# A change to a kernel

A Trainium2 kernel in raw Bass. Each change is traced through the code before it is run; then its result is given, and at the end why.

## The inputs

From the reference program:

~~~python
kernel_name = 'mk_audio_tower_d1_tok_audfeat512_r4_f71301'
~~~

The reference program's inputs, by name, type and shape:

~~~text
x: float32 [64, 750, 64]
L0_tok_weight: float32 [128, 192]
L0_tok_bias: float32 [1, 128]
L0_attn_f_in_proj: float32 [512, 128]
L0_attn_f_conv_w: float32 [256, 4]
L0_attn_f_conv_b: float32 [256]
L0_attn_f_x_proj: float32 [40, 256]
L0_attn_f_dt_w: float32 [256, 8]
L0_attn_f_dt_b: float32 [256]
L0_attn_f_A_log: float32 [256, 16]
L0_attn_f_Dv: float32 [256]
L0_attn_f_out_proj: float32 [128, 256]
L0_attn_b_in_proj: float32 [512, 128]
L0_attn_b_conv_w: float32 [256, 4]
L0_attn_b_conv_b: float32 [256]
L0_attn_b_x_proj: float32 [40, 256]
L0_attn_b_dt_w: float32 [256, 8]
L0_attn_b_dt_b: float32 [256]
L0_attn_b_A_log: float32 [256, 16]
L0_attn_b_Dv: float32 [256]
L0_attn_b_out_proj: float32 [128, 256]
L0_attn_ln_g: float32 [128]
L0_attn_ln_b: float32 [128]
L0_ffn_W: float32 [7, 160, 160]
L0_ffn_b: float32 [7, 160]
~~~

## The kernel

This version passes the check below. Parts that the changes do not touch are left out, as marked.

~~~python
from contextlib import ExitStack
import concourse.bass as bass
from concourse import mybir
F32 = mybir.dt.float32
BF16 = mybir.dt.bfloat16
ALU = mybir.AluOpType
ACT = mybir.ActivationFunctionType
SEQS, T, DM = 64, 250, 128
K2 = 96
DI, NS, RANK = 256, 16, 8
TAPS = 4
SC = 2
TC = SC * T
NCH = SEQS // SC
PHASES = 2 * NCH
TP, NT = 125, 4
PAD = TAPS - 1
TW = T + 2 * PAD
# ... lines 19 to 44 stand in the diff
    found = []
    for r in sorted(table):
        for phase, at in ((m, k), (m + 1, k - UNITS)):
            done = 0
            for step, count in table[r]:
                if step == at and phase < PHASES:
                    found += [(phase, r, n) for n in range(done, done + count)]
                done += count
    return found
# ... lines 54 to 64 left out
def w_count(table, m, r):
    return m * len(table) + sorted(table).index(r) + 1
def b_products(n):
    m, k = divmod(n, UNITS)
# ... lines 69 to 90 stand in the diff
    return JOB[j] % 2
def filled_at(*j):
    return JOB[j] + 1
def drained_at(*j):
    return JOB[j] // 2 + 1
def audio_tower_kernel(nc, x_t, tok_w, tok_b, dirs, ln_g, ln_b, eye, eye3, minus_eye, out):
    with ExitStack() as ctx:
        def sb(name, shape, dt=F32):
            return ctx.enter_context(nc.sbuf_tensor(name, shape, dt))
        def sem(name):
            return ctx.enter_context(nc.semaphore(name))
        tokw = sb("tokw", [K2 + 1, 2, DM])
        lng = sb("lng", [TP, DM])
        lnb = sb("lnb", [TP, DM])
        ident = sb("ident", [128, 128])
        eyes = sb("eyes", [K2, 32])
# ... lines 107 to 113 stand in the diff
        dtw = sb("dtw", [XR, 2, DI])
        dtb = sb("dtb", [128, 2, 2])
        a_neg = sb("a_neg", [128, 2, 2, NS])
        dskip = sb("dskip", [128, 2, 2])
        skipw = sb("skipw", [128, 2, 2, 128])
# ... lines 119 to 127 stand in the diff
        minus_mean = sb("minus_mean", [TP, 3, NT])
        vareps = sb("vareps", [TP, 3, NT])
        rstd = sb("rstd", [TP, 3, NT])
        shift = sb("shift", [TP, 3, NT])
        gain = sb("gain", [TP, NT])
        xc = [sb(f"xc{j}", [128, 2, TC]) for j in range(3)]
        gate = [sb(f"gate{j}", [128, 2, TC]) for j in range(3)]
        delta = [sb(f"delta{j}", [128, 2, TC]) for j in range(2)]
        u = [sb(f"u{j}", [128, 2, TC]) for j in range(2)]
        ut = [sb(f"ut{j}", [TP, NT, DI]) for j in range(2)]
        bt = [sb(f"bt{j}", [TP, NT, NS]) for j in range(2)]
        w = [sb(f"w{j}", [TP, 2, NT, DI]) for j in range(WRING)]
        parts = [sb(f"parts{j}", [K2, TC], BF16) for j in range(2)]
        c_all = sb("c_all", [128, CRING, 2, TC])
        cwb = c_all[:].rearrange("p j n t -> p (j n t)")[:, 0:2 * TAPS * DI].rearrange("p (d k e) -> p d k e", d=2, k=TAPS)
# ... lines 143 to 150 stand in the diff
        g_ps = [ctx.enter_context(nc.psum_tensor(f"g_ps{j}", [128, 2 * BANK], F32)) for j in range(2)]
        y_ps = [ctx.enter_context(nc.psum_tensor(f"y_ps{j}", [128, BANK], F32)) for j in range(2)]
        m_ps = [ctx.enter_context(nc.psum_tensor(f"m_ps{j}", [128, BANK], F32)) for j in range(2)]
        loaded = sem("loaded")
        setup_dve = sem("setup_dve")
        setup_act = sem("setup_act")
        setup_pool = sem("setup_pool")
        x_loaded = sem("x_loaded")
        c_written = sem("c_written")
        c_ready = [sem(f"c_ready{j}") for j in range(CRING)]
        job_filled = sem("job_filled")
        drained = [sem(f"drained{j}") for j in range(2)]
        ln_step = [sem(f"ln_step{n}") for n in range(3)]
# ... lines 164 to 170 stand in the diff
        b_filled = sem("b_filled")
        dbx_ready = sem("dbx_ready")
        da_ready = sem("da_ready")
        scanned = sem("scanned")
        hc_ready = sem("hc_ready")
        summed = sem("summed")
        yt_ready = sem("yt_ready")
        s_ready = sem("s_ready")
        q_ready = sem("q_ready")
        h1_step = sem("h1_step")
        h1_ready = sem("h1_ready")
        out_ready = sem("out_ready")
        out_stored = sem("out_stored")
# ... lines 184 to 198 stand in the diff
        def _(sp):
            sp.dma_start(xin[0:K2], x_v[0]).then_inc(x_loaded, 16)
            for dst, src in loads:
                sp.dma_start(dst, src).then_inc(loaded, 16)
            def fetch(c):
                sp.wait_ge(job_filled, filled_at("tokens", c - 1, 0))
                sp.dma_start(xin[0:K2], x_v[c]).then_inc(x_loaded, 16)
# ... lines 206 to 208 left out
            def write_c(m):
                wait_drained(sp, "xproj", m, 0)
                if m > 1:
                    sp.wait_ge(hc_ready, UNITS * (m - 1))
                sp.dma_start(c_rows[m % 2], dbl[NS:2 * NS, :]).then_inc(c_written, 16)
            def spread_c(pair):
                m, r = divmod(pair, PAIRS)
                if r == 0:
                    sp.wait_ge(c_written, 16 * (m + 1))
                if pair >= CRING:
                    sp.wait_ge(hc_ready, 2 * (pair - CRING) + 2)
                rows = c_rows[m % 2][2 * r:2 * r + 2, :]
# ... lines 221 to 226 stand in the diff
            for m in range(PHASES):
                i, d = divmod(m, 2)
                for k in range(UNITS):
                    if k == STORE and d == 1 and i > 0:
                        store(i - 1)
                    if k == XPROJ + 1 and m + 1 < PHASES:
                        write_c(m + 1)
# ... lines 234 to 241 stand in the diff
        def _(pe):
            pe.wait_ge(loaded, LOADED)
            def bank(*j):
                if JOB[j] >= 2:
                    pe.wait_ge(drained[bank_of(*j)], drained_at(*j) - 1)
                return m_ps[bank_of(*j)]
            def turned(dst, src, rows, first=True, last=True):
                return pe.matmul(dst, src, ident[0:rows, 0:rows], start=first, stop=last, is_transpose=True,
                                 skip_group_check=True)
            def tokens(c):
                pe.wait_ge(x_loaded, 16 * (c + 1))
                m = bank("tokens", c, 0)
                for j in range(NT):
                    for half_k in range(2):
                        rows = K2 + half_k
                        mm = pe.matmul(m[0:TP, j * DM:(j + 1) * DM], xin[0:rows, half_k, j * TP:(j + 1) * TP],
                                       tokw[0:rows, half_k, :], start=half_k == 0, stop=half_k == 1)
                mm.then_inc(job_filled, 1)
            def turn(c):
                pe.wait_ge(z_ready, c + 1)
                m = bank("turn", c, 0)
                for j in range(NT):
                    mm = pe.transpose(m[:, j * TP:(j + 1) * TP], z[c % 3][:, j, :], ident[0:TP, 0:TP])
                mm.then_inc(job_filled, 1)
            def columns(m):
                return m[:, 0:TC].rearrange("p (s t) -> p s t", s=SC)
            def conv(p, db, part):
                d = p % 2
                if part == 0:
                    wait_drained(pe, "turn", p // 2, 0)
                m = bank("conv", p, db)
                for k in range(2 * part, 2 * part + 2):
                    moving = zt[:, :, k:k + T] if d == 0 else zt[:, :, TW - 1 - k:TW - 1 - k - T:-1]
                    mm = pe.matmul(columns(m), convw[d][:, k, db * 128:(db + 1) * 128], moving,
                                   start=k == 0, stop=k == TAPS - 1)
                if part == 1:
                    mm.then_inc(job_filled, 1)
            def gates(p, db):
# ... lines 280 to 286 stand in the diff
                for db in range(2):
                    wait_drained(pe, "conv", p, db)
                    mm = pe.matmul(m[0:XR, 0:TC], xpw[:, p % 2, db, :], xc[p % 3][:, db, :],
                                   start=db == 0, stop=db == 1)
                mm.then_inc(job_filled, 1)
            def split(p, n):
                m = bank("split", p, n)
                pe.matmul(m[0:K2, 0:TC], minus[:, n - 1, :], parts[p % 2][:], start=False, stop=True,
                          skip_group_check=True).then_inc(job_filled, 1)
            def dt_proj(p, db):
                wait_drained(pe, "xproj", p, 0)
                m = bank("dt", p, db)
                pe.matmul(m[:, 0:TC], dtw[DT0:XR, p % 2, db * 128:(db + 1) * 128], dbl[DT0:XR, :],
                          start=True, stop=True).then_inc(job_filled, 1)
            def turn_b(p):
                wait_drained(pe, "xproj", p, 0)
                m = bank("bt", p, 0)
                for j in range(NT):
                    mm = turned(m[0:TP, j * NS:(j + 1) * NS], dbl[0:NS, j * TP:(j + 1) * TP], NS)
                mm.then_inc(job_filled, 1)
            def turn_u(p, db):
                pe.wait_ge(u_ready, 2 * p + db + 1)
                m = bank("ut", p, db)
                for j in range(NT):
                    mm = turned(m[0:TP, j * 128:(j + 1) * 128], u[p % 2][:, db, j * TP:(j + 1) * TP], 128)
                mm.then_inc(job_filled, 1)
            def y_back(p, db):
                m = bank("y", p, db)
                pe.matmul(m[:, 0:TC], skipw[:, p % 2, db, :], xc[p % 3][:, db, :], start=True, stop=False,
                          skip_group_check=True)
                pe.wait_ge(yt_ready, 2 * p + db + 1)
                for j in range(NT):
                    mm = turned(m[:, j * TP:(j + 1) * TP], yts[db][:, j * 128:(j + 1) * 128], TP, first=False,
                                last=j == NT - 1)
                mm.then_inc(job_filled, 1)
            def out_proj(c, part):
                for n in range(4):
                    wait_drained(pe, "y", 2 * c + n // 2, n % 2)
                m = bank("tail", c, part)
                for j in range(2):
                    at = (2 * part + j) * TP
                    for n in range(4):
                        mm = pe.matmul(m[0:TP, j * DM:(j + 1) * DM], yg[n // 2][:, n % 2, at:at + TP],
                                       outw[:, n // 2, n % 2, :], start=n == 0, stop=n == 3)
                mm.then_inc(job_filled, 1)
            def fill_g(n):
                p, k = divmod(n, UNITS)
                r, db = divmod(k, 2)
                if n >= 2:
                    pe.wait_ge(scanned, n - 1)
                g = g_ps[n % 2]
                if r in TURNED:
                    if r in W_ACT:
                        pe.wait_ge(w_act, w_count(W_ACT, p, r))
                    else:
                        pe.wait_ge(w_pool, w_count(W_POOL, p, r))
# ... lines 343 to 362 stand in the diff
                r, db = divmod(k, 2)
                if r == 0 and p > 0:
                    pe.wait_ge(yt_ready, 2 * (p - 1) + db + 1)
# ... lines 366 to 372 stand in the diff
            tokens(0)
            turn(0)
            for db in range(2):
                conv(0, db, 0)
                conv(0, db, 1)
# ... lines 378 to 390 stand in the diff
                front, more = m + 1 < PHASES, d == 0 and i + 1 < NCH
                for k in range(UNITS):
# ... lines 393 to 400 stand in the diff
                        if k == GATES:
                            gates(m + 1, 0)
# ... lines 403 to 429 stand in the diff
                add_up(n)
            y_back(PHASES - 1, 0)
            y_back(PHASES - 1, 1)
            out_proj(NCH - 1, 0)
            out_proj(NCH - 1, 1)
        @block.scalar
        def _(act):
            act.wait_ge(loaded, LOADED)
            act.activation(a_neg[:], a_neg[:], ACT.Exp).then_inc(setup_act, 1)
            def bank(*j):
# ... lines 440 to 456 stand in the diff
                m = bank("turn", c, 0)
                act.activation(zt[:, :, PAD:PAD + T], m[:, 0:TC].rearrange("p (s t) -> p s t", s=SC),
                               ACT.Copy).then_inc(drained[bank_of("turn", c, 0)], 1)
            def silus(p):
# ... lines 461 to 464 left out
                for db in range(2):
                    m = bank("conv", p, db)
                    act.activation(xc[p % 3][:, db, :], m[:, 0:TC], ACT.Silu,
                                   bias=convb[:, d, db:db + 1]).then_inc(drained[bank_of("conv", p, db)], 1)
            def gates(p, db):
# ... lines 470 to 472 left out
                act.activation(gate[p % 3][:, db, :], m[:, 0:TC],
                               ACT.Silu).then_inc(drained[bank_of("gate", p, db)], 1)
            def xproj(p):
                if p > 0:
                    act.wait_ge(job_filled, filled_at("bt", p - 1, 0))
                    act.wait_ge(c_written, 16 * p)
                if p > 1:
                    act.wait_ge(b_filled, UNITS * (p - 1))
                m = bank("xproj", p, 0)
                act.activation(dbl[:], m[0:XR, 0:TC], ACT.Copy)
                act.activation(parts[p % 2][:], m[0:K2, 0:TC],
                               ACT.Copy).then_inc(drained[bank_of("xproj", p, 0)], 1)
            def split(p, n):
                m = bank("split", p, n)
                act.activation(parts[p % 2][:], m[0:K2, 0:TC], ACT.Copy).then_inc(drained[bank_of("split", p, n)], 1)
            def softplus(p, db):
# ... lines 489 to 491 left out
                act.activation(delta[p % 2][:, db, :], m[:, 0:TC], ACT.Softplus,
                               bias=dtb[:, p % 2, db:db + 1]).then_inc(drained[bank_of("dt", p, db)], 1)
            def bt_copy(p):
                if p > 1 and W_POOL:
                    act.wait_ge(w_pool, len(W_POOL) * (p - 1))
                m = bank("bt", p, 0)
                act.activation(bt[p % 2][:].rearrange("p j n -> p (j n)"), m[0:TP, 0:NT * NS],
                               ACT.Copy).then_inc(drained[bank_of("bt", p, 0)], 1)
# ... lines 500 to 504 left out
            def make_w(p, r, n):
                e, j = divmod(n, NT)
                if n == 0:
                    wait_drained(act, "bt", p, 0)
                    wait_drained(act, "ut", p, 1)
                    if w_index(p, r) >= WRING:
                        q, v = divmod(w_index(p, r) - WRING, len(TURNED))
                        act.wait_ge(b_filled, UNITS * q + 2 * TURNED[v] + 2)
                op = act.activation(w[w_index(p, r) % WRING][:, e, j, :], ut[p % 2][:, j, :], ACT.Copy,
                                    scale=bt[p % 2][:, j, 2 * r + e:2 * r + e + 1])
                if n == 2 * NT - 1:
                    op.then_inc(w_act, 1)
            def yt_copy(p, db):
                act.wait_ge(summed, UNITS * p + UNITS - 1 + db)
                if p > 0:
                    act.wait_ge(job_filled, filled_at("y", p - 1, db))
                act.activation(yts[db][:], y_ps[db][0:TP, :], ACT.Copy).then_inc(yt_ready, 1)
            def out_half(c, part):
                if c > 0:
                    act.wait_ge(out_ready, c)
                m = bank("tail", c, part)
                act.activation(s[:, 2 * part:2 * part + 2, :].rearrange("p j n -> p (j n)"), m[0:TP, 0:2 * DM],
                               ACT.Copy, scale=0.5).then_inc(drained[bank_of("tail", c, part)], 1)
# ... lines 528 to 544 left out
            def decay(n):
                p, k = divmod(n, UNITS)
                r, db = divmod(k, 2)
                if r == 0:
                    wait_drained(act, "dt", p, db)
                if n >= RING:
# ... lines 551 to 557 stand in the diff
            tokens(0)
            norm_z(0)
            zt_copy(0)
            silus(0)
# ... lines 562 to 578 stand in the diff
                i, d = divmod(m, 2)
                front, more = m + 1 < PHASES, d == 0 and i + 1 < NCH
                for k in range(UNITS):
# ... lines 582 to 593 stand in the diff
                            gates(m + 1, 0)
                            gates(m + 1, 1)
# ... lines 596 to 623 stand in the diff
                        if k == NORM_OUT:
                            norm_out(i - 1)
            yt_copy(PHASES - 1, 0)
            yt_copy(PHASES - 1, 1)
            out_half(NCH - 1, 0)
            out_half(NCH - 1, 1)
# ... lines 630 to 632 left out
        def _(pool):
            pool.memset(half[:], -0.5).then_inc(setup_pool, 1)
            pool.wait_ge(loaded, LOADED)
            def spread(row):
                return row[:].unsqueeze(1).broadcast_to([TP, NT, DM])
            def power(n, c):
                pool.wait_ge(ln_step[n], 2 * c + 2)
                pool.tensor_scalar(minus_mean[:, n, :], meanvar[:, n, :, 0], -1.0, None, ALU.mult)
                pool.tensor_scalar(vareps[:, n, :], meanvar[:, n, :, 1], EPS, None, ALU.add).then_inc(ln_pow[n], 1)
                pool.wait_ge(ln_pow[n], 2 * c + 1)
                pool.tensor_tensor(rstd[:, n, :], vareps[:, n, :], half[:], ALU.pow).then_inc(ln_pow[n], 1)
                pool.wait_ge(ln_pow[n], 2 * c + 2)
                if n == 2:
# ... lines 646 to 654 stand in the diff
                    pool.wait_ge(dbx_ready, b_products(UNITS * (p - 1) - 1))
                    pool.wait_ge(job_filled, filled_at("ut", p - 2, db))
                pool.tensor_tensor(u[p % 2][:, db, :], delta[p % 2][:, db, :], xc[p % 3][:, db, :],
                                   ALU.mult).then_inc(u_ready, 1)
            def make_w(p, r, n):
                e, j = divmod(n, NT)
                if n == 0:
                    wait_drained(pool, "bt", p, 0)
                    wait_drained(pool, "ut", p, 0)
                    wait_drained(pool, "ut", p, 1)
                    if w_index(p, r) >= WRING:
                        q, v = divmod(w_index(p, r) - WRING, len(TURNED))
                        pool.wait_ge(b_filled, UNITS * q + 2 * TURNED[v] + 2)
                op = pool.tensor_scalar(w[w_index(p, r) % WRING][:, e, j, :], ut[p % 2][:, j, :],
                                        bt[p % 2][:, j, 2 * r + e:2 * r + e + 1], None, ALU.mult)
                if n == 2 * NT - 1:
                    op.then_inc(w_pool, 1)
            def times_c(n):
# ... lines 673 to 680 stand in the diff
                pool.tensor_tensor(s[:], s[:], z[c % 3][:], ALU.add).then_inc(s_ready, 1)
# ... lines 682 to 692 stand in the diff
                make_w(*op)
            for m in range(PHASES):
                i, d = divmod(m, 2)
                front, more = m + 1 < PHASES, d == 0 and i + 1 < NCH
                for k in range(UNITS):
# ... lines 698 to 700 left out
                    for op in w_ops(W_POOL, m, k):
                        make_w(*op)
                    if front and k == U0:
# ... lines 704 to 717 stand in the diff
                        if d == 1 and k == POW_OUT:
                            power(2, i - 1)
            times_c(TOTAL - 1)
            add_z(NCH - 1)
            power(1, NCH - 1)
            residual(NCH - 1)
            power(2, NCH - 1)
        @block.vector
        def _(dve):
# ... lines 727 to 739 stand in the diff
                                      ALU.mult).then_inc(setup_dve, 1)
            dve.wait_ge(setup_act, 1)
            dve.tensor_scalar(a_neg[:], a_neg[:], -1.0, None, ALU.mult).then_inc(setup_dve, 1)
            def statistics(n, src, c):
                for j in range(NT):
                    op = dve.bn_stats(stats[:, n, j, :], src[:, j, :])
                op.then_inc(ln_step[n], 1)
                dve.wait_ge(ln_step[n], 2 * c + 1)
                for j in range(NT):
                    op = dve.bn_aggr(meanvar[:, n, j, :], stats[:, n, j, :])
                op.then_inc(ln_step[n], 1)
            def times_b(n):
                p, k = divmod(n, UNITS)
# ... lines 753 to 759 stand in the diff
                p, k = divmod(n, UNITS)
                dve.wait_ge(da_ready, n + 1)
                if n >= HRING:
                    dve.wait_ge(summed, n - (HRING - 1))
                if k // 2 in TURNED:
# ... lines 765 to 773 stand in the diff
                dve.wait_ge(job_filled, filled_at("y", p, db))
                if p > 1:
                    dve.wait_ge(job_filled, filled_at("tail", p // 2 - 1, 1))
                dst = yg[d][:, db, :].rearrange("p (s t) -> p s t", s=SC)
                dst = dst if d == 0 else dst[:, :, ::-1]
                y = m_ps[bank_of("y", p, db)][:, 0:TC]
                dve.tensor_tensor(dst, gate[p % 3][:, db, :].rearrange("p (s t) -> p s t", s=SC),
# ... lines 781 to 802 stand in the diff
                        statistics(1, s, i - 1)
                    if i > 0 and d == 1 and k == STATS_OUT:
                        dve.wait_ge(h1_ready, i)
# ... lines 806 to 810 left out
            for n, ready in ((1, s_ready), (2, h1_ready)):
                dve.wait_ge(ready, NCH)
                dve.wait_ge((q_ready, out_ready)[n - 1], NCH - 1)
                statistics(n, s, NCH - 1)
def kernel(x, L0_tok_weight, L0_tok_bias, L0_attn_ln_g, L0_attn_ln_b, L0_ffn_W, L0_ffn_b, **attn):
# ... lines 816 to 825 left out
    tokens = np.asarray(x).reshape(SEQS * T, 2 * K2)
# ... lines 827 to 851 left out
~~~

## The check

Each version is built for the chip and then run in the instruction-level simulator with its race detector on. The run must end, and the outputs must be finite and agree with the reference within bounds. A version can fail by a data race, a semaphore race, a deadlock, NaN or inf, wrong values, a read of memory that it has not written, or a refusal by the build. The simulator fills memory that was never written with NaN and refuses most reads of bytes that still belong to an earlier tile.

## Change 1, to the kernel above

~~~diff
--- before.py
+++ after.py
@@ -19,26 +19,25 @@
 PAIRS = NS // 2
 UNITS = 2 * PAIRS
 TOTAL = PHASES * UNITS
-UC = 2 * TC
-RING = 4
-HRING = 6
+RING = 5
+HRING = 5
 CRING = 3
-WRING = 2
+WRING = 3
 XR = 3 * 2 * NS + RANK
 DT0 = 3 * 2 * NS
 BANK = 512
-EDGE = BANK
+UC = BANK + TC
 EPS = 1e-5
 EXP_SET = 6
 SOFTPLUS_SET = 24
-DA_AHEAD = 2
+DA_AHEAD = 3
 LAG = 3
-CONV, GATES, XPROJ, SPLIT1, SPLIT2, U0, U1, Y_BACK, BT, UT0, UT1 = 0, 4, 5, 6, 7, 7, 8, 8, 9, 10, 11
-TOKENS, TAIL_AT, TURN = 0, 12, 13
-STATS_Z, TAKE_H0, POW_Z, NORM_Z = 2, 3, 5, 8
-ADD_Z, STATS_Q, POW_Q, NORM_Q = 13, 14, 15, 1
-RESIDUAL, STATS_OUT, POW_OUT, NORM_OUT, STORE = 3, 5, 6, 8, 10
-W_ACT = {1: [(-3, 2), (-2, 2), (-1, 2), (0, 2)], 3: [(1, 2), (2, 2), (3, 2), (5, 2)], 5: [(6, 2), (7, 2), (8, 2), (9, 2)], 7: [(9, 2), (10, 2), (11, 2), (12, 2)]}
+CONV, GATES, XPROJ, BT, SPLIT1, Y0, SPLIT2, Y1, DT, U0, U1, UT0, UT1 = 0, 4, 5, 6, 6, 6, 7, 8, 9, 11, 12, 13, 14
+TURN, TAIL0, TAIL1, TOKENS = 10, 11, 14, 15
+STATS_Z, POW_Z, NORM_Z = 1, 3, 8
+ADD_Z, STATS_Q, POW_Q, NORM_Q = 0, 1, 3, 5
+RESIDUAL, STATS_OUT, POW_OUT, NORM_OUT, STORE = 6, 8, 9, 11, 12
+W_ACT = {2: [(-2, 4), (-1, 4)], 4: [(0, 2), (1, 2), (2, 2), (3, 2)], 6: [(6, 3), (7, 3), (8, 2)], 7: [(10, 2), (11, 3), (12, 3)]}
 W_POOL = {}
 TURNED = sorted(list(W_ACT) + list(W_POOL))
 def w_ops(table, m, k):
@@ -69,22 +68,22 @@
     here = [j for j in range(k + 1) if j // 2 not in TURNED]
     return m * 2 * (PAIRS - len(TURNED)) + len(here)
 def front_jobs(m):
-    return ([("conv", m, 0), ("conv", m, 1), ("gate", m, 0), ("gate", m, 1), ("xproj", m, 0),
-             ("dt", m, 0), ("split", m, 1), ("dt", m, 1), ("split", m, 2)],
-            [("bt", m, 0), ("ut", m, 0), ("ut", m, 1)])
+    ends = [("y", m - 2, 0), ("y", m - 2, 1), ("dt", m, 0)] if m > 1 else [("dt", m, 0)]
+    return ([("conv", m, 0), ("conv", m, 1), ("gate", m, 0), ("gate", m, 1), ("xproj", m, 0), ("bt", m, 0),
+             ("split", m, 1), ends[0], ("split", m, 2), *ends[1:], ("dt", m, 1)],
+            [("ut", m, 0), ("ut", m, 1)])
 def all_jobs():
-    early, late_ones = front_jobs(0)
-    jobs = [("tokens", 0, 0), ("turn", 0, 0)] + early + late_ones
+    early, ends = front_jobs(0)
+    jobs = [("tokens", 0, 0), ("turn", 0, 0)] + early + ends + [("tokens", 1, 0)]
     for m in range(PHASES):
         i, d = divmod(m, 2)
-        early, late_ones = front_jobs(m + 1) if m + 1 < PHASES else ([], [])
-        more = d == 0 and i + 1 < NCH
-        jobs += [("tokens", i + 1, 0)] if more else []
+        early, ends = front_jobs(m + 1) if m + 1 < PHASES else ([("y", m - 1, 0), ("y", m - 1, 1)], [])
         jobs += early
-        jobs += [("y", m - 1, 0), ("y", m - 1, 1)] if m > 0 else []
-        jobs += late_ones
-        jobs += [("tail", i - 1, 0), ("tail", i - 1, 1)] if d == 0 and i > 0 else []
-        jobs += [("turn", i + 1, 0)] if more else []
+        jobs += [("turn", i + 1, 0)] if d == 0 and i + 1 < NCH else []
+        jobs += [("tail", i - 1, 0)] if d == 0 and i > 0 else []
+        jobs += ends
+        jobs += [("tail", i - 1, 1)] if d == 0 and i > 0 else []
+        jobs += [("tokens", i + 2, 0)] if d == 1 and i + 2 < NCH else []
     return jobs + [("y", PHASES - 1, 0), ("y", PHASES - 1, 1), ("tail", NCH - 1, 0), ("tail", NCH - 1, 1)]
 JOB = {j: n for n, j in enumerate(all_jobs())}
 def bank_of(*j):
@@ -107,7 +106,7 @@
         minus32 = sb("minus32", [K2, 2, K2])
         pick = sb("pick", [K2, NS, 128], BF16)
         minus = sb("minus", [K2, 2, K2], BF16)
-        inw = [sb(f"inw{d}", [128, 2 * DI]) for d in range(2)]
+        inw = [sb(f"inw{d}", [128, DI]) for d in range(2)]
         convw = [sb(f"convw{d}", [128, TAPS, DI]) for d in range(2)]
         convb = sb("convb", [128, 2, 2])
         xpw = sb("xpw", [128, 2, 2, XR])
@@ -119,9 +118,8 @@
         outw = sb("outw", [128, 2, 2, DM])
         half = sb("half", [TP, NT])
         xin = sb("xin", [K2 + 1, 2, TC])
-        h0 = sb("h0", [TP, NT, DM])
+        h0 = [sb(f"h0{j}", [TP, NT, DM]) for j in range(3)]
         z = [sb(f"z{j}", [TP, NT, DM]) for j in range(3)]
-        h0b = [sb(f"h0b{j}", [TP, NT, DM]) for j in range(3)]
         zt = sb("zt", [128, SC, TW])
         stats = sb("stats", [TP, 3, NT, 6])
         meanvar = sb("meanvar", [TP, 3, NT, 2])
@@ -143,8 +141,8 @@
         yts = [sb(f"yts{db}", [TP, NT * 128]) for db in range(2)]
         yg = [sb(f"yg{d}", [128, 2, TC]) for d in range(2)]
         dbl = sb("dbl", [XR, TC])
-        da = [sb(f"da{j}", [128, 2, SC, T]) for j in range(RING)]
-        h = [sb(f"hc{j}", [128, 2, TC]) for j in range(HRING)]
+        da = [sb(f"da{j}", [128, UC]) for j in range(RING)]
+        h = [sb(f"hc{j}", [128, 2 * BANK]) for j in range(HRING)]
         s = sb("s", [TP, NT, DM])
         out_sb = sb("out_sb", [TP, NT, DM])
         c_rows = [nc.dram_tensor(f"c_rows{j}", (NS, TC), F32, kind="Internal").ap() for j in range(2)]
@@ -164,7 +162,6 @@
         ln_pow = [sem(f"ln_pow{n}") for n in range(3)]
         ln_ready = [sem(f"ln_ready{n}") for n in range(3)]
         z_ready = sem("z_ready")
-        h0b_taken = sem("h0b_taken")
         u_ready = sem("u_ready")
         w_act = sem("w_act")
         w_pool = sem("w_pool")
@@ -184,15 +181,20 @@
         block = ctx.enter_context(nc.Block())
         out_v = out.rearrange("(c j p) n -> c p j n", j=NT, p=TP)
         x_v = x_t.rearrange("h p (c t) -> c p h t", t=TC)
+        xiw = [h[d][:, 0:DI] for d in range(2)]
         loads = [(tokw[0:K2], tok_w.rearrange("h p n -> p h n")), (tokw[K2:K2 + 1, 1, :], tok_b),
                  (lng[:], ln_g.partition_broadcast(TP)), (lnb[:], ln_b.partition_broadcast(TP)),
                  (ident[:], eye), (eyes[:], eye3), (minus32[:], minus_eye)]
         for d, (in_w, conv_w, conv_b, xproj_w, dt_w, dt_b, a_log, d_skip, out_w) in enumerate(dirs):
-            loads += [(inw[d][:], in_w), (cwb[:, d], conv_w.partition_broadcast(128)), (convb[:, d], conv_b),
+            loads += [(xiw[d], in_w[:, 0:DI]), (inw[d][:], in_w[:, DI:2 * DI]), (cwb[:, d], conv_w.partition_broadcast(128)), (convb[:, d], conv_b),
                       (xpw[:, d], xproj_w), (dtw[DT0:XR, d], dt_w), (dtb[:, d], dt_b), (a_neg[:, d], a_log),
                       (dskip[:, d], d_skip), (outw[:, d], out_w)]
         LOADED = 16 * len(loads)
-        SETUP_DVE = 1 + RING + 1 + 2 + 2 * TAPS + 1 + 4
+        SETUP_DVE = 1 + RING + 2 + 1 + 2 + 2 * TAPS + 1 + 4
+        def states(tile):
+            return tile[:, 0:TC], tile[:, BANK:UC]
+        def paired(tile):
+            return tile[:, 0:2 * BANK].rearrange("p (n t) -> p n t", n=2)[:, :, 0:TC]
         def wait_drained(eng, *j):
             eng.wait_ge(drained[bank_of(*j)], drained_at(*j))
         @block.sync
@@ -221,6 +223,7 @@
                 sp.dma_start(c_all[:, pair % CRING], rows.partition_broadcast(128)).then_inc(c_ready[pair % CRING], 16)
             fetch(1)
             write_c(0)
+            fetch(2)
             sp.wait_ge(setup_dve, SETUP_DVE)
             for pair in range(CRING):
                 spread_c(pair)
@@ -234,8 +237,8 @@
                     pair = (UNITS * m + k - 3) // 2 + CRING
                     if k % 2 == 1 and CRING <= pair < PHASES * PAIRS:
                         spread_c(pair)
-                    if k == TOKENS + 2 and d == 0 and i + 2 < NCH:
-                        fetch(i + 2)
+                    if k == UNITS - 1 and d == 1 and i + 3 < NCH:
+                        fetch(i + 3)
             store(NCH - 1)
             sp.wait_ge(out_stored, 16 * NCH)
         @block.tensor
@@ -280,7 +283,7 @@
                 d = p % 2
                 m = bank("gate", p, db)
                 moving = zt[:, :, PAD:PAD + T] if d == 0 else zt[:, :, PAD + T - 1:PAD - 1:-1]
-                pe.matmul(columns(m), inw[d][:, DI + db * 128:DI + (db + 1) * 128], moving,
+                pe.matmul(columns(m), inw[d][:, db * 128:(db + 1) * 128], moving,
                           start=True, stop=True).then_inc(job_filled, 1)
             def xproj(p):
                 m = bank("xproj", p, 0)
@@ -343,20 +346,14 @@
                     src = w[w_index(p, r) % WRING]
                     for e in range(2):
                         for j in range(NT):
-                            at = e * TC + j * TP
-                            cut = EDGE - at if at < EDGE < at + TP else TP
-                            tile = src[:, e, j, db * 128:(db + 1) * 128]
-                            for c0, c1 in ((0, cut), (cut, TP)) if cut < TP else ((0, TP),):
-                                mm = pe.matmul(g[:, at + c0:at + c1], tile, ident[0:TP, c0:c1], start=True, stop=True,
-                                               is_transpose=cut == TP, skip_group_check=True)
+                            at = e * BANK + j * TP
+                            mm = turned(g[:, at:at + TP], src[:, e, j, db * 128:(db + 1) * 128], TP)
                     mm.then_inc(b_filled, 1)
                 else:
                     if k <= 1:
                         wait_drained(pe, "split", p, 2)
                     pe.matmul(g[:, 0:TC], pick[:, 2 * r, :], parts[p % 2][:], start=True, stop=True)
-                    pe.matmul(g[:, TC:EDGE], pick[:, 2 * r + 1, :], parts[p % 2][:, 0:EDGE - TC],
-                              start=True, stop=True)
-                    pe.matmul(g[:, EDGE:UC], pick[:, 2 * r + 1, :], parts[p % 2][:, EDGE - TC:TC],
+                    pe.matmul(g[:, BANK:UC], pick[:, 2 * r + 1, :], parts[p % 2][:],
                               start=True, stop=True).then_inc(b_filled, 1)
             def add_up(n):
                 p, k = divmod(n, UNITS)
@@ -366,7 +363,7 @@
                 pe.wait_ge(hc_ready, n + 1)
                 for e in range(2):
                     for j in range(NT):
-                        mm = turned(y_ps[db][0:TP, j * 128:(j + 1) * 128], h[n % HRING][:, e, j * TP:(j + 1) * TP], 128,
+                        mm = turned(y_ps[db][0:TP, j * 128:(j + 1) * 128], states(h[n % HRING])[e][:, j * TP:(j + 1) * TP], 128,
                                     first=r == 0 and e == 0 and j == 0, last=r == PAIRS - 1 and e == 1)
                 mm.then_inc(summed, 1)
             pe.wait_ge(setup_dve, SETUP_DVE)
@@ -378,13 +375,14 @@
             gates(0, 0)
             gates(0, 1)
             xproj(0)
+            turn_b(0)
+            split(0, 1)
             dt_proj(0, 0)
-            split(0, 1)
+            split(0, 2)
             dt_proj(0, 1)
-            split(0, 2)
-            turn_b(0)
             turn_u(0, 0)
             turn_u(0, 1)
+            tokens(1)
             fill_g(0)
             for m in range(PHASES):
                 i, d = divmod(m, 2)
@@ -393,8 +391,6 @@
                     n = UNITS * m + k
                     if n + 1 < TOTAL:
                         fill_g(n + 1)
-                    if more and k == TOKENS:
-                        tokens(i + 1)
                     if front:
                         if CONV <= k < CONV + 4:
                             conv(m + 1, (k - CONV) // 2, (k - CONV) % 2)
@@ -403,27 +399,35 @@
                             gates(m + 1, 1)
                         if k == XPROJ:
                             xproj(m + 1)
-                        if k == SPLIT1:
-                            dt_proj(m + 1, 0)
-                            split(m + 1, 1)
-                            dt_proj(m + 1, 1)
-                        if k == SPLIT2:
-                            split(m + 1, 2)
-                    if m > 0 and k == Y_BACK:
-                        y_back(m - 1, 0)
-                        y_back(m - 1, 1)
-                    if front:
                         if k == BT:
                             turn_b(m + 1)
+                        if k == SPLIT1:
+                            split(m + 1, 1)
+                    if m > 0 and k == Y0:
+                        y_back(m - 1, 0)
+                    if m == 0 and k == Y0:
+                        dt_proj(1, 0)
+                    if front and k == SPLIT2:
+                        split(m + 1, 2)
+                    if m > 0 and k == Y1:
+                        y_back(m - 1, 1)
+                    if front and k == DT:
+                        if m > 0:
+                            dt_proj(m + 1, 0)
+                        dt_proj(m + 1, 1)
+                    if more and k == TURN:
+                        turn(i + 1)
+                    if d == 0 and i > 0 and k == TAIL0:
+                        out_proj(i - 1, 0)
+                    if front:
                         if k == UT0:
                             turn_u(m + 1, 0)
                         if k == UT1:
                             turn_u(m + 1, 1)
-                    if d == 0 and i > 0 and k == TAIL_AT:
-                        out_proj(i - 1, 0)
+                    if d == 0 and i > 0 and k == TAIL1:
                         out_proj(i - 1, 1)
-                    if more and k == TURN:
-                        turn(i + 1)
+                    if d == 1 and i + 2 < NCH and k == TOKENS:
+                        tokens(i + 2)
                     if n >= LAG:
                         add_up(n - LAG)
             for n in range(TOTAL - LAG, TOTAL):
@@ -440,17 +444,18 @@
                 act.wait_ge(job_filled, filled_at(*j))
                 return m_ps[bank_of(*j)]
             def tokens(c):
-                if c > 0:
-                    act.wait_ge(h0b_taken, c)
+                if c >= 3:
+                    act.wait_ge(h1_ready, c - 2)
                 m = bank("tokens", c, 0)
-                act.activation(h0[:].rearrange("p j n -> p (j n)"), m[0:TP, :],
+                act.activation(h0[c % 3][:].rearrange("p j n -> p (j n)"), m[0:TP, :],
                                ACT.Copy).then_inc(drained[bank_of("tokens", c, 0)], 1)
             def norm_z(c):
                 act.wait_ge(ln_ready[0], c + 1)
                 if c >= 3:
                     act.wait_ge(s_ready, c - 2)
                 for j in range(NT):
-                    op = act.activation(z[c % 3][:, j, :], h0[:, j, :], ACT.Identity, bias=shift[:, 0, j:j + 1],
+                    op = act.activation(z[c % 3][:, j, :], h0[c % 3][:, j, :], ACT.Identity,
+                                        bias=shift[:, 0, j:j + 1],
                                         scale=rstd[:, 0, j:j + 1])
                 op.then_inc(z_ready, 1)
             def zt_copy(c):
@@ -551,7 +556,7 @@
                     act.wait_ge(scanned, n - (RING - 1))
                 steps = delta[p % 2][:, db, :].rearrange("p (s t) -> p s t", s=SC)[:, :, 1:T]
                 for j in range(2):
-                    op = act.activation(da[n % RING][:, j, :, 1:T], steps, ACT.Exp,
+                    op = act.activation(states(da[n % RING])[j].rearrange("p (s t) -> p s t", s=SC)[:, :, 1:T], steps, ACT.Exp,
                                         scale=a_neg[:, p % 2, db, 2 * r + j:2 * r + j + 1])
                 op.then_inc(da_ready, 1)
             act.wait_ge(setup_dve, SETUP_DVE)
@@ -562,17 +567,18 @@
             gates(0, 0)
             gates(0, 1)
             xproj(0)
+            bt_copy(0)
+            split(0, 1)
             load_set(SOFTPLUS_SET)
             softplus(0, 0)
-            split(0, 1)
+            split(0, 2)
             softplus(0, 1)
-            split(0, 2)
             load_set(EXP_SET)
             for n in range(DA_AHEAD):
                 decay(n)
-            bt_copy(0)
             ut_copy(0, 0)
             ut_copy(0, 1)
+            tokens(1)
             for op in w_before(W_ACT):
                 make_w(*op)
             for m in range(PHASES):
@@ -582,12 +588,8 @@
                     n = UNITS * m + k
                     if n + DA_AHEAD < TOTAL:
                         decay(n + DA_AHEAD)
-                    if more and k == TOKENS:
-                        tokens(i + 1)
                     if m > 0 and k in (LAG - 1, LAG):
                         yt_copy(m - 1, k - LAG + 1)
-                    for op in w_ops(W_ACT, m, k):
-                        make_w(*op)
                     if front:
                         if k == GATES:
                             silus(m + 1)
@@ -596,28 +598,34 @@
                             load_set(EXP_SET)
                         if k == XPROJ:
                             xproj(m + 1)
+                        if k == BT:
+                            bt_copy(m + 1)
                         if k == SPLIT1:
+                            split(m + 1, 1)
+                        if k == SPLIT2:
+                            split(m + 1, 2)
+                        if k == DT:
                             load_set(SOFTPLUS_SET)
                             softplus(m + 1, 0)
-                            split(m + 1, 1)
                             softplus(m + 1, 1)
                             load_set(EXP_SET)
-                        if k == SPLIT2:
-                            split(m + 1, 2)
                     if more and k == NORM_Z:
                         norm_z(i + 1)
+                    if more and k == TURN:
+                        zt_copy(i + 1)
+                    if d == 0 and i > 0 and k == TAIL0:
+                        out_half(i - 1, 0)
                     if front:
-                        if k == BT:
-                            bt_copy(m + 1)
                         if k == UT0:
                             ut_copy(m + 1, 0)
                         if k == UT1:
                             ut_copy(m + 1, 1)
-                    if d == 0 and i > 0 and k == TAIL_AT:
-                        out_half(i - 1, 0)
+                    if d == 0 and i > 0 and k == TAIL1:
                         out_half(i - 1, 1)
-                    if more and k == TURN:
-                        zt_copy(i + 1)
+                    for op in w_ops(W_ACT, m, k):
+                        make_w(*op)
+                    if d == 1 and i + 2 < NCH and k == TOKENS:
+                        tokens(i + 2)
                     if d == 1 and i > 0:
                         if k == NORM_Q:
                             norm_q(i - 1)
@@ -646,9 +654,6 @@
                     pool.tensor_scalar(gain[:], rstd[:, n, :], 1.0, None, ALU.add)
                 pool.tensor_tensor(shift[:, n, :], minus_mean[:, n, :], rstd[:, n, :],
                                    ALU.mult).then_inc(ln_ready[n], 1)
-            def take_h0(c):
-                wait_drained(pool, "tokens", c, 0)
-                pool.tensor_tensor(h0b[c % 3][:], h0[:], spread(lnb), ALU.add).then_inc(h0b_taken, 1)
             def make_u(p, db):
                 wait_drained(pool, "dt", p, db)
                 if p > 1:
@@ -673,8 +678,8 @@
                 pair = n // 2
                 pool.wait_ge(c_ready[pair % CRING], 16 * (pair // CRING + 1))
                 pool.wait_ge(scanned, n + 1)
-                pool.tensor_tensor(h[n % HRING][:], h[n % HRING][:], c_all[:, pair % CRING],
-                                   ALU.mult).then_inc(hc_ready, 1)
+                hc = paired(h[n % HRING])
+                pool.tensor_tensor(hc, hc, c_all[:, pair % CRING], ALU.mult).then_inc(hc_ready, 1)
             def add_z(c):
                 wait_drained(pool, "tail", c, 0)
                 wait_drained(pool, "tail", c, 1)
@@ -682,11 +687,12 @@
             def residual(c):
                 pool.wait_ge(q_ready, c + 1)
                 pool.tensor_tensor(s[:], s[:], spread(lng), ALU.mult).then_inc(h1_step, 1)
-                pool.wait_ge(h1_step, c + 1)
-                pool.tensor_tensor(s[:], s[:], h0b[c % 3][:], ALU.add).then_inc(h1_ready, 1)
+                pool.wait_ge(h1_step, 2 * c + 1)
+                pool.tensor_tensor(s[:], s[:], spread(lnb), ALU.add).then_inc(h1_step, 1)
+                pool.wait_ge(h1_step, 2 * c + 2)
+                pool.tensor_tensor(s[:], s[:], h0[c % 3][:], ALU.add).then_inc(h1_ready, 1)
             pool.wait_ge(setup_pool, 1)
             power(0, 0)
-            take_h0(0)
             make_u(0, 0)
             make_u(0, 1)
             for op in w_before(W_POOL):
@@ -704,14 +710,12 @@
                         make_u(m + 1, 0)
                     if front and k == U1:
                         make_u(m + 1, 1)
-                    if more and k == TAKE_H0:
-                        take_h0(i + 1)
                     if more and k == POW_Z:
                         power(0, i + 1)
                     if i > 0:
-                        if d == 0 and k == ADD_Z:
+                        if d == 1 and k == ADD_Z:
                             add_z(i - 1)
-                        if d == 0 and k == POW_Q:
+                        if d == 1 and k == POW_Q:
                             power(1, i - 1)
                         if d == 1 and k == RESIDUAL:
                             residual(i - 1)
@@ -727,13 +731,15 @@
             dve.memset(zt[:], 0.0).then_inc(setup_dve, 1)
             for j in range(RING):
                 dve.memset(da[j][:], 0.0).then_inc(setup_dve, 1)
+            for j in range(2):
+                dve.memset(g_ps[j][:, TC:BANK], 0.0).then_inc(setup_dve, 1)
             dve.memset(xin[K2:K2 + 1, :, :], 1.0).then_inc(setup_dve, 1)
             dve.wait_ge(loaded, LOADED)
             dve.tensor_copy(pick[:], eyes[:, 0:NS].unsqueeze(2).broadcast_to([K2, NS, 128])).then_inc(setup_dve, 1)
             dve.tensor_copy(minus[:], minus32[:]).then_inc(setup_dve, 1)
             for d in range(2):
                 for k in range(TAPS):
-                    dve.tensor_tensor(convw[d][:, k, :], inw[d][:, 0:DI], cwb[:, d, k, :],
+                    dve.tensor_tensor(convw[d][:, k, :], xiw[d], cwb[:, d, k, :],
                                       ALU.mult).then_inc(setup_dve, 1)
                 for db in range(2):
                     dve.tensor_scalar(skipw[:, d, db, :], ident[:], dskip[:, d, db:db + 1], None,
@@ -753,7 +759,7 @@
                 r, db = divmod(k, 2)
                 dve.wait_ge(u_ready, 2 * p + db + 1)
                 dve.wait_ge(b_filled, n + 1)
-                g = g_ps[n % 2][:, 0:UC].rearrange("p (n t) -> p n t", n=2)
+                g = paired(g_ps[n % 2])
                 dve.tensor_tensor(g, u[p % 2][:, db, :].unsqueeze(1).broadcast_to([128, 2, TC]), g,
                                   ALU.mult).then_inc(dbx_ready, 1)
             def scan(n):
@@ -765,9 +771,8 @@
                     dve.wait_ge(b_filled, n + 1)
                 else:
                     dve.wait_ge(dbx_ready, b_products(n))
-                dve.tensor_tensor_scan(h[n % HRING][:].rearrange("p n t -> p (n t)"),
-                                       da[n % RING][:].rearrange("p n s t -> p (n s t)"),
-                                       g_ps[n % 2][:, 0:UC], 0.0, ALU.mult, ALU.add).then_inc(scanned, 1)
+                dve.tensor_tensor_scan(h[n % HRING][:, 0:UC], da[n % RING][:], g_ps[n % 2][:, 0:UC], 0.0,
+                                       ALU.mult, ALU.add).then_inc(scanned, 1)
             def gated(p, db):
                 d = p % 2
                 wait_drained(dve, "gate", p, db)
@@ -781,22 +786,22 @@
                                   y.rearrange("p (s t) -> p s t", s=SC),
                                   ALU.mult).then_inc(drained[bank_of("y", p, db)], 1)
             wait_drained(dve, "tokens", 0, 0)
-            statistics(0, h0, 0)
+            statistics(0, h0[0], 0)
             for m in range(PHASES):
                 i, d = divmod(m, 2)
                 more = d == 0 and i + 1 < NCH
                 for k in range(UNITS):
                     n = UNITS * m + k
-                    if m > 0 and k in (Y_BACK + 1, Y_BACK + 2):
-                        gated(m - 1, k - Y_BACK - 1)
+                    if m > 0 and k in (Y0 + 1, Y1 + 1):
+                        gated(m - 1, 0 if k == Y0 + 1 else 1)
                     if (k // 2) not in TURNED:
                         times_b(n)
                     scan(n)
                     if more and k == STATS_Z:
                         wait_drained(dve, "tokens", i + 1, 0)
                         dve.wait_ge(z_ready, i + 1)
-                        statistics(0, h0, i + 1)
-                    if i > 0 and d == 0 and k == STATS_Q:
+                        statistics(0, h0[(i + 1) % 3], i + 1)
+                    if i > 0 and d == 1 and k == STATS_Q:
                         dve.wait_ge(s_ready, i)
                         if i > 1:
                             dve.wait_ge(q_ready, i - 1)
~~~

### Trace

1. Hunks in order.
- Constants: RING 4→5, HRING 6→5, WRING 2→3, UC 1000→1012, DA_AHEAD 3, new unit slots, W_ACT keys 2, 4, 6, 7.
- `front_jobs`/`all_jobs`: m_ps job order, hence bank parity.
- `inw` halved; `h0` becomes a ring of 3; `h0b` and `h0b_taken` go.
- `da` becomes [128,1012] and `h` [128,1024], split at column 512; `xiw` aliases `h[0]`, `h[1]`.
- SETUP_DVE gains 2; `states`, `paired` are added.
- SP: `fetch(2)` early, `fetch(i+3)` at k=15.
- PE: `fill_g` by banks, `add_up` by states, new job places.
- ACT: tokens wait, decay views, order.
- Pool: three-step `residual`, `paired` product, moved `add_z`/`power`.
- DVE: gap memsets, `xiw`, flat scan, gated slots.

2. Does PE issue jobs in `all_jobs` order? Prologue: tokens0, turn0, conv×2, gate×2, xproj, bt, split1, dt0, split2, dt1, ut0, ut1, tokens1: equal to the list. Phase 0: k=6 gives bt, split1, dt(1,0); k=7 split2; k=9 dt(1,1) alone; k=10 turn; k=13, 14 ut. Equal. Phase 1: k=6 bt, split1, y(0,0); k=7 split2; k=8 y(0,1); k=9 dt, dt; ut; k=15 tokens(2). Equal. Phase 2: turn 10, tail0 11, ut0 13, ut1 then tail1 at 14. Equal. Phase 127: y at 6 and 8, then the closing four. ACT and DVE drain each bank in that order, and each refill waits for `drained_at - 1`, so the increments on one `drained` semaphore form a single chain.

3. `split` accumulates with `start=False` onto the xproj result. Can a job between them overwrite it? With xproj at j, bt is j+1, split1 j+2, y0 or dt0 j+3, split2 j+4. The three share a parity and nothing else of that parity stands between them. Another bank's `first_mm` clears only its own bank's bits (the Trainium skill's PSUM page). The accumulation survives.

4. `dbl` is now read by dt after bt, yet ACT `xproj(p)` still names only `filled_at("bt", p - 1, 0)`. Is dt(p-1,1) protected? `bank("xproj", p, 0)` waits for the later xproj(p) job; PE matmuls complete in program order, as the Trainium skill's TensorE page states, so both dt reads are over. `c_written, 16 * p` covers the DMA reader.

5. Scan gap. Each scan reads `g_ps[:, 0:1012]` and `da[:, 0:1012]`. Who writes columns 500..511? `da` is memset whole and decay writes only t≥1 of 0..499 and 512..1011. `dve.memset(g_ps[j][:, TC:BANK], 0.0)` writes the PSUM gap; fills write 0..499 and 512..1011, and times_b uses `paired`. `start=True` clears bits, not data. In the gap the state is 0·prev+0=0, and column 512 has da 0, so state two starts fresh. The memsets precede PE's fills through setup_dve, and the scan waits on those fills.

6. SETUP_DVE: 1+5+2+1+2+8+1+4=24; increments are zt 1, da 5, g_ps 2, xin 1, pick/minus 2, convw 8, skipw 4, a_neg 1, also 24. No waiter starts short.

7. `xiw` in `h[0]`, `h[1]`: the DMA counts in LOADED (taken from `len(loads)`), and convw reads follow `dve.wait_ge(loaded, LOADED)`. Scan 0 writes h[0] after da_ready, whose producer waited for setup_dve 24. Ordered.

8. Rings. decay(5) waits scanned 1, so scan(0) has left da slot 0. scan(5) waits summed 1, so add_up(0) has read h slot 0; scan(32) waits summed 28, meaning add_up(27), slot 2. Does HRING=5 deadlock? PE within unit n has summed n-3 and filled n+2 units, allowing scan n+1; ACT unit n needs scanned n-1. There is slack in both.

9. `w` ring of 3, index 4p+v. r=2 of p needs (p-1, r=4) filled: PE k=8, used by ACT at k=14. r=4 needs r=6 of p-1 (PE k=12). r=6 needs r=7 of p-1. r=7 of p needs b_filled 16p+6, PE k=4, while ACT starts at k=10. Each key's counts sum to 8. Completion order 2, 4, 6, 7 matches `w_count`. At k=14 `ut_copy(m+1,1)` stands before `w_ops`, so `make_w(m+1,2)` does not wait on a later line.

10. h0 ring: the removed Pool wait protected a single h0. Now tokens(c≥3) waits h1_ready c-2, i.e. residual(c-3). tokens(3) comes at phase 3, k=15, and residual(0) in phase 3, k=6; no cycle. DVE's statistics of c-3 precede through ln_ready and norm_z. z: norm_z(3) waits s_ready 1, add_z(0) in phase 3 k=0; norm_z(3) is called with i=2, phase 4 k=8. Fine.

11. `residual`: h1_step reaches 2c+1 then 2c+2 between the three in-place Pool operations, each waited on. The sum s·lng+lnb+h0 keeps its value apart from rounding.

12. Norm chain in an odd phase: tail drained (previous k=14), add_z 0, stats 1, power 3, norm_q 5, residual 6, stats 8, power 9, norm_out 11, store 12. Each step follows its producer, and SP has spread all this phase's pairs by k=11. Front chain: stats 1, power 3, norm_z 8, turn 10.

13. SP: fetch(2) waits tokens(1) before any spread; PE reaches tokens(1) needing only u_ready and drains. fetch(3) at phase 1 k=15 waits tokens(2), whose PE place needs no pair beyond those spread. Last fetch(31), last tokens(31), both at i=28 and i=29.

14. y: PE dt1 at k=9 (j+7) waits y1 drained, which DVE does before scan(9); y1 at k=8 waits y0 drained at DVE k=7. Then tail0 at k=11. xc and gate rings of 3: conv(m+2) lies behind y(m-1), drained first.

15. Space in bytes: constants and weights 26304, xin 4000, h0+z 12288, zt and statistics 2640, xc+gate 24000, delta+u 16000, ut+bt 8704, w 24576, parts 2000, c_all 12000, yts 4096, yg 8000, dbl 2000, da 20240, h 20480, s+out 4096: 191424 per partition, below the about 208 KiB usable. PSUM is 4+2+2=8 banks. The flat scan takes SBUF and one PSUM input, which is legal.

16. Omitted waits in `silus`, `softplus`, `ut_copy`, `norm_q` and the Pool loop head cannot be read. On the printed lines no fault is found. The riskiest new access is the scan over the PSUM gap, closed by the g_ps memset counted in SETUP_DVE. The forecast is that the version passes.

Verdict before the run: it passes the check (chance of passing: 85 in 100).

### Result

The version passed the check. It also gave the right result on a Trainium2 chip.

## Why change 1 passed

A near version deadlocked:

~~~text
DeadlockException: Deadlock detected!
simulate(): machine quiescent with 22 timeline(s) still parked — deadlock:
  core 0 I-1549: parked on SemWait { wait: SyncWait { sync_type: semaphore, id: 111, ant_name: Some("drained1"), wait_mode: sem_ge_imm, wait_value: Some(6), wait_reg: None }, receive_overhead_ns: 29 }
  core 0 I-23148: parked on SemWait { wait: SyncWait { sync_type: semaphore, id: 109, ant_name: Some("job_filled"), wait_mode: sem_ge_imm, wait_value: Some(13), wait_reg: None }, receive_overhead_ns: 8 }
[cut]
~~~

From that version to this one:

~~~diff
--- before.py
+++ after.py
@@ -68,17 +68,15 @@
     here = [j for j in range(k + 1) if j // 2 not in TURNED]
     return m * 2 * (PAIRS - len(TURNED)) + len(here)
-def front_jobs(m, y=()):
+def front_jobs(m):
+    ends = [("y", m - 2, 0), ("y", m - 2, 1), ("dt", m, 0)] if m > 1 else [("dt", m, 0)]
     return ([("conv", m, 0), ("conv", m, 1), ("gate", m, 0), ("gate", m, 1), ("xproj", m, 0), ("bt", m, 0),
-             ("split", m, 1), *y[:1], ("split", m, 2), *y[1:], ("dt", m, 0), ("dt", m, 1)],
+             ("split", m, 1), ends[0], ("split", m, 2), *ends[1:], ("dt", m, 1)],
             [("ut", m, 0), ("ut", m, 1)])
 def all_jobs():
-    early, ends = front_jobs(0, [("tokens", 1, 0), None])
-    jobs = [("tokens", 0, 0), ("turn", 0, 0)] + early + ends
+    early, ends = front_jobs(0)
+    jobs = [("tokens", 0, 0), ("turn", 0, 0)] + early + ends + [("tokens", 1, 0)]
     for m in range(PHASES):
         i, d = divmod(m, 2)
-        if m + 1 < PHASES:
-            early, ends = front_jobs(m + 1, [("y", m - 1, 0), ("y", m - 1, 1)] if m > 0 else [None, None])
-        else:
-            early, ends = [("y", m - 1, 0), ("y", m - 1, 1)], []
+        early, ends = front_jobs(m + 1) if m + 1 < PHASES else ([("y", m - 1, 0), ("y", m - 1, 1)], [])
         jobs += early
         jobs += [("turn", i + 1, 0)] if d == 0 and i + 1 < NCH else []
@@ -88,5 +86,5 @@
         jobs += [("tokens", i + 2, 0)] if d == 1 and i + 2 < NCH else []
     return jobs + [("y", PHASES - 1, 0), ("y", PHASES - 1, 1), ("tail", NCH - 1, 0), ("tail", NCH - 1, 1)]
-JOB = {j: n for n, j in enumerate(all_jobs()) if j is not None}
+JOB = {j: n for n, j in enumerate(all_jobs())}
 def bank_of(*j):
     return JOB[j] % 2
@@ -380,10 +378,10 @@
             turn_b(0)
             split(0, 1)
-            tokens(1)
+            dt_proj(0, 0)
             split(0, 2)
-            dt_proj(0, 0)
             dt_proj(0, 1)
             turn_u(0, 0)
             turn_u(0, 1)
+            tokens(1)
             fill_g(0)
             for m in range(PHASES):
@@ -408,4 +406,6 @@
                     if m > 0 and k == Y0:
                         y_back(m - 1, 0)
+                    if m == 0 and k == Y0:
+                        dt_proj(1, 0)
                     if front and k == SPLIT2:
                         split(m + 1, 2)
@@ -413,5 +413,6 @@
                         y_back(m - 1, 1)
                     if front and k == DT:
-                        dt_proj(m + 1, 0)
+                        if m > 0:
+                            dt_proj(m + 1, 0)
                         dt_proj(m + 1, 1)
                     if more and k == TURN:
@@ -569,8 +570,7 @@
             bt_copy(0)
             split(0, 1)
-            tokens(1)
-            split(0, 2)
             load_set(SOFTPLUS_SET)
             softplus(0, 0)
+            split(0, 2)
             softplus(0, 1)
             load_set(EXP_SET)
@@ -579,4 +579,5 @@
             ut_copy(0, 0)
             ut_copy(0, 1)
+            tokens(1)
             for op in w_before(W_ACT):
                 make_w(*op)
@@ -588,6 +589,4 @@
                     if n + DA_AHEAD < TOTAL:
                         decay(n + DA_AHEAD)
-                    for op in w_ops(W_ACT, m, k):
-                        make_w(*op)
                     if m > 0 and k in (LAG - 1, LAG):
                         yt_copy(m - 1, k - LAG + 1)
@@ -624,4 +623,6 @@
                     if d == 0 and i > 0 and k == TAIL1:
                         out_half(i - 1, 1)
+                    for op in w_ops(W_ACT, m, k):
+                        make_w(*op)
                     if d == 1 and i + 2 < NCH and k == TOKENS:
                         tokens(i + 2)
~~~

The most fragile place is the numbering of PSUM jobs. `bank_of`, `filled_at` and `drained_at` all derive from a job's list index, so every index needs a real fill and a real drain.

The near version put a `None` in the list to keep bank parity. `enumerate` counted it, and `if j is not None` removed only the key. Index 11 was therefore a hole after split2 at 10, with dt0 at 12 and dt1 at 13. After `dt_proj(0, 0)`, `job_filled` stood at 12, while `softplus(0, 0)` needed `filled_at` = 13. `dt_proj(0, 1)` needed drained1 at 6, but the odd indices 1, 3, 5, 7 and 9 give 5. These are the two printed waits. The message gives no source lines, but its semaphores and values match this pair.

The passing version fills the slot with a real job: `ends = [("y", m - 2, 0), ("y", m - 2, 1), ("dt", m, 0)] if m > 1 else [("dt", m, 0)]`, followed by `ends[0]` between the splits. The prologue becomes xproj 6, bt 7, split1 8, dt0 9, split2 10, dt1 11. `dt_proj(1, 0)` at Y0 does the same in phase 0. Parity holds without a hole. The deciding rule, index equals number of fills, comes from the code.

The trace in hindsight. The forecast was right. Step 2 decided it by matching the issue order to the list, and step 3 by the parity of xproj, split1 and split2. Step 9 closed a further risk: with `w_ops` ahead of `ut_copy` at k=14, as in the near version, `make_w(m+1,2)` would wait on a later ACT drain (not run to that point).

False: step 1, "SETUP_DVE gains 2": it goes from 21 to 24. Step 2, "Phase 127": `PHASES` is 64, so the last is 63. Step 13, "needing only u_ready and drains": PE also waits on loaded, setup_dve, z_ready and x_loaded.

Step 15's total recounts to 191424. The pass settles for this run the waits on left-out lines that step 16 names.

To carry over. When semaphore targets and banks come from a job's index in a list, check that every index, placeholders included, has one fill and one drain, and that PE follows the list's order and the draining engines drain each bank in that order, in the prologue and the first phase too.
